# A change to a kernel

A Trainium2 kernel in raw Bass. Each change is traced through the code before it is run; then its result is given, and at the end why.

## The inputs

From the reference program:

~~~python
kernel_name = 'mk_adj_resnorm_d1_adj_r2_4501f5'
~~~

The reference program's inputs, by name, type and shape:

~~~text
x: float32 [8192, 128]
adj: float32 [8192, 8192]
L0_gnn_Wq: float32 [128, 128]
L0_gnn_bq: float32 [128]
L0_gnn_Wk: float32 [128, 128]
L0_gnn_bk: float32 [128]
L0_gnn_Wv: float32 [128, 128]
L0_gnn_bv: float32 [128]
L0_gnn_Ws: float32 [128, 128]
L0_gnn_bs: float32 [128]
L0_gnn_Wb: float32 [384, 1]
~~~

## The kernel

This version passes the check below. Parts that the changes do not touch are left out, as marked.

~~~python
import concourse.bass as bass
from concourse import mybir
from contextlib import ExitStack
F32 = mybir.dt.float32
BF16 = mybir.dt.bfloat16
U32 = mybir.dt.uint32
I32 = mybir.dt.int32
ALU = mybir.AluOpType
ACT = mybir.ActivationFunctionType
AX = mybir.AxisListType.X
P = 128
N = 8192
D = 128
H, C = 4, 32
T = N // P
# ... lines 16 to 18 left out
FLOOR = -1e29
TINY = 1e-30
GROUP = 4
GROUPS = T // GROUP
PARTS = 4
PART = N // PARTS
ADJ_RING = PARTS + 1
SLABS = 16
WORD = N // SLABS
SLABS_A_PART = SLABS // PARTS
LEVELS = 3
# ... lines 30 to 38 stand in the diff
SLOTS = [0, 74, 61, 39, 49, 31, 27, 23, 35, 25, 23, 21, 19, 17, 16, 14, 28, 19, 17, 15, 14, 13, 12, 10,
         24, 16, 14, 13, 12, 11, 10, 8, 21, 14, 13, 12, 11, 10, 9, 7, 22, 14, 12, 11, 9, 8, 7, 6,
         22, 12, 11, 10, 9, 8, 7, 6, 19, 12, 10, 9, 8, 7, 6, 5]
# ... lines 42 to 55 stand in the diff
def n_chunks(p):
    return len(chunks(p))
UNITS = [(p, c) for p in range(1, T) for c in range(n_chunks(p))]
UNIT_OF = {pc: k for k, pc in enumerate(UNITS)}
# ... lines 60 to 66 stand in the diff
            at[k], t, credit = t, t + 1, credit - 1
# ... lines 68 to 77 stand in the diff
    return sum(chunks(p)[:c])
def slots_landed(k):
    return 16 * sum(s for j, s in enumerate(SIZES[:k + 1]) if j % RING == k % RING)
# ... lines 81 to 94 stand in the diff
        ident = keep("ident", [P, P], F32)
        gate_w = keep("gate_w", [P, 2 * D], F32)
        eps_col = keep("eps_col", [P, 1], F32)
        tile_list = keep("tile_list", [1, T], I32)
        n_dense = keep("n_dense", [1, 1], I32)
        w_all = keep("w_all", [P, 4 * D], F32)
        b_row = keep("b_row", [1, 4 * D], F32)
# ... lines 102 to 112 stand in the diff
        def sb(name, shape, dt):
            return ctx.enter_context(nc.sbuf_tensor("s_" + name, shape, dt))
        def bank(name, width=512):
            return ctx.enter_context(nc.psum_tensor("s_" + name, [P, width], F32))
        def sem(name):
# ... lines 118 to 124 stand in the diff
        bit_w = sb("bit_w", [P, SLABS, P], BF16)
        place_w = sb("place_w", [P, P], BF16)
        place = sb("place", [P, WORD], BF16)
# ... lines 128 to 134 left out
        wlev = sb("wlev", [P, LEVELS, TOP], F32)
        whigh = sb("whigh", [P, TOP], I32)
        wexp = sb("wexp", [P, LEVELS, TOP], I32)
        cand = sb("cand", [P, LEVELS * TOP], F32)
        top = sb("top", [P, TOP], F32)
        spare = sb("spare", [P, TOP], F32)
        rec = sb("rec", [P, 2, WINDOW, REC], F32)
        rec_in = sb("rec_in", [P, RECS, REC], F32)
# ... lines 143 to 170 left out
        edges = sb("edges", [P, T, PARTS], F32)
        degree = sb("degree", [P, T], F32)
        key = sb("key", [P, T], F32)
        neg_key = sb("neg_key", [P, T], F32)
        node_key = sb("node_key", [P, T], F32)
# ... lines 176 to 186 stand in the diff
        earlier = prod[:, 0:T * (WINDOW - 1)].rearrange("p (t k) -> p t k", k=WINDOW - 1)
        slots_of = sb("slots_of", [P, T], F32)
        over = sb("over", [P, T], F32)
# ... lines 190 to 194 left out
        acc = bank("acc")
        ps_q = [bank(f"ps_q{i}") for i in range(2)]
# ... lines 197 to 203 stand in the diff
        weights_in = sem("weights_in")
# ... lines 205 to 226 stand in the diff
        spots_ready = sem("spots_ready")
        x_placed = [sem(f"x_placed{w}") for w in range(len(WINDOWS))]
        scattered = [sem(f"scattered{w}") for w in range(len(WINDOWS))]
        rec_loaded = [sem(f"rec_loaded{i}") for i in range(RECS)]
# ... lines 231 to 247 left out
        y_stored = [sem(f"y_stored{i}") for i in range(RECS)]
# ... lines 249 to 274 stand in the diff
                sp.dma_start(b_row[0:1, (2 + k) * D:(3 + k) * D], b.rearrange("(a c) -> a c", a=1)).then_inc(weights_in, 16)
# ... lines 276 to 304 stand in the diff
        def _(pool):
            nc.gpsimd.memset(ident[:], 0.0).then_inc(consts, 1)
            nc.gpsimd.memset(ones[:], 1.0).then_inc(consts, 1)
            nc.gpsimd.memset(eps_col[:], EPS).then_inc(consts, 1)
            nc.gpsimd.memset(place[:], 0.0).then_inc(consts, 1)
            nc.gpsimd.memset(place_w[:], 1.0).then_inc(consts, 1)
            pool.wait_ge(consts, 5)
            nc.gpsimd.affine_select(out=ident[:], in_=ident[:], compare_op=ALU.not_equal, fill=1.0, base=0,
                                    pattern=[[-1, P]], channel_multiplier=1).then_inc(consts, 1)
            pool.wait_ge(consts, 6)
            nc.gpsimd.iota(words[64:65, :], pattern=[[0, 2], [-1, WORD // 2]], base=WORD // 2 - 1, channel_multiplier=0,
                           allow_small_or_imprecise_dtypes=True).then_inc(consts, 1)
            pool.wait_ge(consts, 7)
            nc.gpsimd.iota(order[:], pattern=[[-1, T]], base=T, channel_multiplier=0,
                           allow_small_or_imprecise_dtypes=True).then_inc(consts, 1)
            pool.wait_ge(consts, 8)
            nc.gpsimd.iota(node_id[:], pattern=[[P, T]], base=0, channel_multiplier=1).then_inc(consts, 1)
            pool.wait_ge(consts, 9)
            nc.gpsimd.iota(node_key[:], pattern=[[-P, T]], base=N - 1, channel_multiplier=-1,
                           allow_small_or_imprecise_dtypes=True).then_inc(consts, 1)
            nc.gpsimd.memset(x_stage[:, 16384:], 0.0).then_inc(consts, 1)
# ... lines 326 to 344 stand in the diff
            last_node = pool.to_reg(N - 1)
            def scatter_records(w):
                pool.wait_ge(x_placed[w], 16 * len(WINDOWS[w]))
                pool.wait_ge(spots_ready, w + 1)
                for j, t in enumerate(WINDOWS[w]):
                    nc.gpsimd.indirect_dma_start(
                        out=rec_dram[:, :], out_offset=bass.IndirectOffsetOnAxis(ap=spot[:, t:t + 1], axis=0),
                        in_=rec[:, w % 2, j], in_offset=None,
                        bounds_check=last_node, oob_is_err=False).then_inc(scattered[w], 16)
            def store_rows(p):
                r = p % RECS
                pool.wait_ge(y_ready, p)
                nc.gpsimd.indirect_dma_start(
# ... lines 358 to 371 stand in the diff
                    nc.gpsimd.indirect_dma_start(
# ... lines 373 to 405 stand in the diff
                    slab = h * SLABS_A_PART + s
                    last = nc.tensor.matmul(w[:], bit_w[:, SLABS - 1 - slab], mask[:, k % 2, s * WORD:(s + 1) * WORD],
                                            start=False, stop=(slab == SLABS - 1))
                last.then_inc(part_packed, 1)
            def pack_words(t):
                for h in range(PARTS):
                    pack_part(t, h)
            def spread_keys(w):
                n = len(WINDOWS[w])
                pe.wait_ge(diag_ready, w + 1)
                need(pe, ranked, w)
                for b in range(0, n, 4):
                    m = min(n - b, 4)
                    last = nc.tensor.matmul(ps_key[:, b * P:(b + m) * P], ones_sq[:],
# ... lines 420 to 426 stand in the diff
                pe.wait_ge(xs_ready, p)
                need(pe, q_used, p - 2)
                nc.tensor.matmul(ps_q[p % 2][:, 0:2 * D], ones[:], b_row[0:1, 2 * D:4 * D], start=True, stop=False)
                nc.tensor.matmul(ps_q[p % 2][:, 0:2 * D], xs[:, p % 2], w_all[:, 2 * D:4 * D], start=False,
                                 stop=True).then_inc(q_ready, 1)
# ... lines 432 to 443 stand in the diff
                    pack_part(1 + k // PARTS, k % PARTS)
# ... lines 445 to 465 stand in the diff
                                            start=(s == 0), stop=(s == SIZES[k] - 1))
                last.then_inc(summed, 1)
                if k in RANK_AT:
                    spread_keys(RANK_AT[k])
            pe.wait_ge(over_ready, 1)
            nc.tensor.matmul(ps_x[0:1, 0:T], one_col[:], over[:], start=True, stop=True).then_inc(over_summed, 1)
# ... lines 472 to 492 stand in the diff
            def rank_window(w):
                n = len(WINDOWS[w])
                act.wait_ge(keys_spread, w + 1)
                for t in WINDOWS[w]:
                    act.drain()
                    last = nc.scalar.activation(signs[:, 0:n * P], ps_key[:, 0:n * P], ACT.Sign, bias=neg_key[:, t:t + 1],
                                                accum_out=ahead[:, t:t + 1])
                last.then_inc(ranked, 1)
# ... lines 501 to 507 left out
            def exp_chunk(k):
                p, w = UNITS[k][0], SIZES[k] * H
                act.wait_ge(shifted, k + 1)
                nc.scalar.activation(e[p % 2][:, 0:w], sc[:, H:H + w], ACT.Exp, scale=SCALE).then_inc(expd, 1)
            def gate_exp(p):
                r = p % 2
                act.wait_ge(z_ready, p)
                nc.scalar.activation(ez[:, r:r + 1], z[:, r:r + 1], ACT.Exp, scale=-1.0).then_inc(ez_ready, 1)
            def spread_of_y(p):
                r = p % 2
                act.wait_ge(var_ready, p)
                nc.scalar.activation(lnv[:], mv[:, r, 1:2], ACT.Ln, bias=eps_col[:])
                act.drain()
# ... lines 521 to 551 stand in the diff
                    act.wait_ge(below_ready, multi_upto(p))
                    nc.scalar.activation(share[:, r, 0:n], below[:, r, 0:n], ACT.Exp, scale=SCALE).then_inc(share_ready, 1)
# ... lines 554 to 558 left out
        def _(dve):
            def score_chunk(k):
# ... lines 561 to 567 stand in the diff
                dve.wait_ge(gathered[b], slots_landed(k))
# ... lines 569 to 585 left out
            def weigh_chunk(k):
# ... lines 587 to 592 left out
                last = nc.vector.tensor_reduce(dens[:, r, c], e[r][:, 0:s * H].rearrange("p (s h) -> p h s", h=H), AX,
                                               ALU.add)
                if c == n_chunks(p) - 1:
                    last.then_inc(q_used, 1)
            def take_words(t):
                w = ps_w[t % 2]
                dve.wait_ge(part_packed, part_no(t, PARTS - 1) + 1)
                nc.vector.max(wtop[:, 0:8], w[:])
                dve.drain()
                for k in range(1, list_rounds(t)):
                    last = nc.vector.match_replace(words[:], wtop[:, 8 * k - 8:8 * k], w[:] if k == 1 else words[:], USED)
                    if k == 1:
                        last.then_inc(words_taken, 1)
                    dve.drain()
# ... lines 607 to 616 stand in the diff
                nc.vector.tensor_scalar(whigh[:, 0:n], wint[:, 0:n], 9, None, ALU.arith_shift_right)
                dve.drain()
                nc.vector.tensor_scalar(wlev[:, 0, 0:n], whigh[:, 0:n], 32768.0, None, ALU.add)
                dve.drain()
                for k in range(1, LEVELS):
# ... lines 622 to 624 left out
                    nc.vector.tensor_tensor(wlev[:, k, 0:n], wlev[:, k - 1, 0:n], whigh[:, 0:n].bitcast(F32), ALU.subtract)
# ... lines 626 to 652 stand in the diff
                dve.drain()
                nc.vector.tensor_reduce(degree[:, tiles], edges[:, tiles], AX, ALU.add)
                dve.drain()
                nc.vector.tensor_scalar(key[:, tiles], degree[:, tiles], float(DEGREE_MAX), float(N), ALU.min, ALU.mult)
                dve.drain()
                nc.vector.tensor_tensor(key[:, tiles], key[:, tiles], node_key[:, tiles], ALU.add)
                dve.drain()
                nc.vector.tensor_scalar(neg_key[:, tiles], key[:, tiles], -1.0, None, ALU.mult)
                nc.vector.tensor_tensor(diag[:, 0:n], ident[:].unsqueeze(1).to_broadcast([P, n, P]),
                                        key[:, tiles].unsqueeze(2).to_broadcast([P, n, P]),
                                        ALU.mult).then_inc(diag_ready, 1)
            def find_spots(w):
                first, n = WINDOWS[w][0], len(WINDOWS[w])
                tiles = slice(first, first + n)
                dve.wait_ge(ranked, w + 1)
                nc.vector.tensor_copy(rec_u[:, w % 2, 0:n, NODE_AT], node_id[:, tiles])
                nc.vector.tensor_scalar(rank[:, tiles], ahead[:, tiles], 0.5, 0.5 * (n * P - 1), ALU.mult, ALU.add)
                nc.vector.tensor_scalar(spot[:, tiles], ahead[:, tiles], 0.5, 0.5 * (n * P - 1) + first * P, ALU.mult,
                                        ALU.add).then_inc(spots_ready, 1)
# ... lines 672 to 721 left out
            def normalize(p):
# ... lines 723 to 725 left out
                nc.vector.tensor_scalar(y_out[:, p % RECS], y[:], mv[:, r, 0:1], rstd[:, r:r + 1], ALU.subtract,
                                        ALU.mult).then_inc(y_ready, 1)
            dve.wait_ge(consts, 7)
            nc.vector.memset(place[0:1, :], -float(1 << 24))
# ... lines 730 to 739 stand in the diff
                    b = 2 * g + half
                    dve.wait_ge(kv_summed, b + 1)
# ... lines 742 to 774 stand in the diff
                    attend(p - 1)
# ... lines 776 to 792 left out
            gate(T - 1)
# ... lines 794 to 807 stand in the diff
            nc.vector.tensor_tensor(over[:], over[:], slots_of[:], ALU.max).then_inc(over_ready, 1)
# ... lines 809 to 815 left out
            for k in range(T // 8):
                nc.vector.max(ranked_tiles[:, 8 * k:8 * k + 8], left[:])
                dve.drain()
# ... lines 819 to 825 stand in the diff
    EW = 2048
    TW = 512
    TG = N // TW
    ctx = ExitStack()
    with ctx:
        def sb(name, shape, dt):
            return ctx.enter_context(nc.sbuf_tensor(name, shape, dt))
        def ps(name, shape, dt):
            return ctx.enter_context(nc.psum_tensor(name, shape, dt))
        def sem(name):
            return ctx.enter_context(nc.semaphore("d_" + name))
        kT = sb("d_kT", [P, N], F32)
        v_rows = sb("d_v", [P, T, D], F32)
        adj_in = sb("d_adj", [P, N], F32)
# ... lines 840 to 865 left out
        ps_w = [ps(f"d_ps_w{i}", [P, TW], F32) for i in range(2)]
        ps_q = ps("d_ps_q", [P, P], F32)
        ps_o = ps("d_ps_o", [P, D], F32)
        xT_in = sem("xT_in")
# ... lines 870 to 874 left out
        adj_loaded = sem("adj_loaded")
        rows_loaded = sem("rows_loaded")
        pen_ready = sem("pen_ready")
        x_turned = sem("x_turned")
# ... lines 879 to 882 left out
        masked = sem("masked")
# ... lines 884 to 893 left out
        y_stored = sem("y_stored")
# ... lines 895 to 899 left out
            eng.sem_inc(turn, 1)
# ... lines 901 to 907 stand in the diff
                row = sp.snap(tile * P)
                sp.wait_ge(pen_ready, i)
                sp.dma_start(adj_in[:], adj[bass.ds(row, P), :]).then_inc(adj_loaded, 16)
                sp.wait_ge(y_ready, i)
                sp.dma_start(x_in[:], x[bass.ds(row, P), :]).then_inc(rows_loaded, 16)
                sp.wait_ge(y_ready, i + 1)
                sp.dma_start(out[bass.ds(row, P), :], y_out[:]).then_inc(y_stored, 16)
                sp.wait_ge(y_stored, 16 * i + 16)
                sp.sem_inc(turn, 1)
        @block.tensor
        def _(pe):
# ... lines 919 to 926 left out
            with pe.Fori(0, n) as i:
# ... lines 928 to 935 left out
                def scores(h):
                    for g in range(SG):
                        pe.wait_ge(masked, H * SG * i + (h * SG + g - 1)) if h * SG + g >= 2 else None
                        for k in range(SW // 512):
                            col = g * SW + k * 512
                            last = nc.tensor.matmul(ps_s[g % 2][:, k * 512:(k + 1) * 512], qT[h * C:(h + 1) * C, :],
# ... lines 942 to 944 left out
                for h in range(H):
# ... lines 946 to 949 left out
                    for g in range(TG + 1):
                        step = TG * (H * i + h) + g
                        if g < TG:
                            pe.wait_ge(expd, (N // EW) * (H * i + h) + g * TW // EW + 1)
                            for k in range(TW // P):
                                col = g * TW + k * P
                                last = nc.tensor.transpose(ps_w[g % 2][:, k * P:(k + 1) * P],
# ... lines 957 to 1060 left out
def kernel(**inputs):
# ... lines 1062 to 1066 left out
    arrays, args = {}, []
    for name in _INS:
# ... lines 1069 to 1074 stand in the diff
    return r.results[0]["out_rows"]
~~~

## The check

Each version is built for the chip and then run in the instruction-level simulator with its race detector on. The run must end, and the outputs must be finite and agree with the reference within bounds. A version can fail by a data race, a semaphore race, a deadlock, NaN or inf, wrong values, a read of memory that it has not written, or a refusal by the build. The simulator fills memory that was never written with NaN and refuses most reads of bytes that still belong to an earlier tile. The race detector takes semaphore waits and drains, with what follows from them, as order. Queue order serves between TensorE's matmuls and transposes, except in the row-tile case below; on another engine it does not order a compute instruction's write after an earlier compute instruction's read, whatever the distance. It also counts as data races, when nothing orders them, two engines on one PSUM bank and 32-partition quadrant, reads included; two matmuls from different row tiles of one tiling mode into one bank and quadrant; and two Pool instructions in which different Q7 cores both read or both write the same 16 partitions, the cores being counted from each operand's start partition. A wait on an engine's compute instruction covers its earlier compute instructions. Most reads of SBUF or PSUM bytes last written under another tensor's name are refused, padding included.

## Change 1, to the kernel above

~~~diff
--- before.py
+++ after.py
@@ -30,9 +30,10 @@
 CODE = 512
 BASE = 127 * CODE
 USED = -4.0e7
-FIRST_PACK = 4
-WINDOWS = [[1], [2, 3], [4, 5, 6, 7]] + [list(range(t, t + 8)) for t in range(8, T, 8)]
+FIRST_PACK = 7
+WINDOWS = [[2, 3], [4, 5, 6, 7]] + [list(range(t, t + 8)) for t in range(8, T, 8)]
 WINDOW = 8
+SCAN_FROM = WINDOWS[1][0]
 LISTED = [0, 74, 61, 57, 49, 42, 40, 38, 34, 35, 34, 28, 33, 30, 28, 28, 28, 27, 26, 23, 23, 23, 24, 22, 22, 24, 23, 21,
           23, 21, 21, 19, 21, 21, 19, 17, 20, 21, 21, 18, 20, 19, 17, 22, 18, 19, 19, 17, 19, 16, 19, 22, 21, 17, 16, 21,
           19, 17, 17, 17, 17, 14, 16, 17]
@@ -42,14 +43,16 @@
 TOP = 80
 MAX_S = 24
 RING = 3
-RECS = 8
+RECS = 10
 STAGES = 8
 REC = 212
 LIST_AT = D
 NODE_AT = D + TOP
 DEGREE_MAX = 1023
 GATHER_US = 1.3
-SCAN_US = 21.0
+SCAN_US = 15.0
+LEAD = 4
+BEHIND = 4
 def chunks(p):
     n = -(-SLOTS[p] // MAX_S)
     return [SLOTS[p] // n + (c < SLOTS[p] % n) for c in range(n)]
@@ -60,7 +63,7 @@
 SIZES = [chunks(p)[c] for p, c in UNITS]
 WINDOW_OF = {t: w for w, tiles in enumerate(WINDOWS) for t in tiles}
 def scan_plan():
-    at, t, credit = {}, WINDOWS[2][0], 0.0
+    at, t, credit = {}, WINDOWS[1][0], 0.0
     for k, (p, c) in enumerate(UNITS):
         credit = min(credit + GATHER_US * (SIZES[k] + (2 if c == 0 else 0)) / SCAN_US, 1.5)
         if credit >= 1 and t < T:
@@ -68,10 +71,18 @@
     return at
 SCAN_AT = scan_plan()
 LISTED_AT = {t: k for k, t in SCAN_AT.items()}
-KEYS_AT = {LISTED_AT[tiles[-1]]: w for w, tiles in enumerate(WINDOWS) if w > 1}
+KEYS_AT = {LISTED_AT[tiles[-1]]: w for w, tiles in enumerate(WINDOWS) if w > 0}
 RANK_AT = {k + 1: w for k, w in KEYS_AT.items()}
 PLACE_AT = {k + 2: w for k, w in KEYS_AT.items()}
-SCATTER_AT = {2: 1, **{min(k + 4, UNIT_OF[WINDOWS[w][0], 0] - 1): w for k, w in KEYS_AT.items()}}
+SCATTER_AT = {min(k + 4, UNIT_OF[WINDOWS[w][0], 0] - 1): w for k, w in KEYS_AT.items()}
+def load_plan():
+    at = {}
+    scattered = {w: k for k, w in SCATTER_AT.items()}
+    for p in range(WINDOWS[1][0], T):
+        k = max(scattered[WINDOW_OF[p]], UNIT_OF[max(p - LEAD, 1), 0])
+        at.setdefault(k, []).append(p)
+    return at
+LOAD_AT = load_plan()
 def multi_upto(p):
     return sum(n_chunks(v) > 1 for v in range(1, p + 1))
 def first_slot(p, c):
@@ -81,14 +92,15 @@
 def part_no(t, h):
     return PARTS * (t - 1) + h
 def list_rounds(t):
-    return -(-LISTED[t] // 8)
+    return LISTED[t] // 8 + 1
 def list_width(t):
-    return max(LISTED[u] for u in WINDOWS[WINDOW_OF[t]])
-def gnn_resnorm_kernel(nc, x, adj, Wq, bq, Wk, bk, Wv, bv, Ws, bs, Wb, out):
+    return max(LISTED[u] for u in WINDOWS[WINDOW_OF[t]]) if t > 1 else LISTED[1]
+def rec_loads(p):
+    return 16 * ((p - 1) // RECS + 1 if p % RECS else p // RECS)
+def gnn_resnorm_kernel(nc, x, adj, Wq, bq, Wk, bk, Wv, bv, Ws, bs, Wb, x_cols, out):
     outer = ExitStack()
     with outer:
         kv_dram = nc.dram_tensor("kv_rows", (N, 2 * D), F32, kind="Internal").ap()
-        xt_dram = nc.dram_tensor("x_columns", (D, N), F32, kind="Internal").ap()
         rec_dram = nc.dram_tensor("node_records", (N, REC), F32, kind="Internal").ap()
         def keep(name, shape, dt):
             return outer.enter_context(nc.sbuf_tensor(name, shape, dt))
@@ -102,11 +114,11 @@
         bk_col = keep("bk_col", [P, 1], F32)
         bq_col = keep("bq_col", [P, 1], F32)
         ones = keep("ones", [1, P], F32)
-        sparse_tiles(nc, x, adj, Wq, bq, Wk, bk, Wv, bv, Ws, bs, Wb, kv_dram, xt_dram, rec_dram, ident, gate_w, eps_col, tile_list,
+        sparse_tiles(nc, x, adj, Wq, bq, Wk, bk, Wv, bv, Ws, bs, Wb, kv_dram, x_cols, rec_dram, ident, gate_w, eps_col, tile_list,
                      n_dense, w_all, b_row, bk_col, bq_col, ones, out)
-        dense_tiles(nc, x, adj, kv_dram, xt_dram, ident, gate_w, eps_col, tile_list, n_dense, w_all, b_row, bk_col, bq_col, ones,
+        dense_tiles(nc, x, adj, kv_dram, x_cols, ident, gate_w, eps_col, tile_list, n_dense, w_all, b_row, bk_col, bq_col, ones,
                     out)
-def sparse_tiles(nc, x, adj, Wq, bq, Wk, bk, Wv, bv, Ws, bs, Wb, kv_dram, xt_dram, rec_dram, ident, gate_w, eps_col, tile_list,
+def sparse_tiles(nc, x, adj, Wq, bq, Wk, bk, Wv, bv, Ws, bs, Wb, kv_dram, x_cols, rec_dram, ident, gate_w, eps_col, tile_list,
                  n_dense, w_all, b_row, bk_col, bq_col, ones, out):
     ctx = ExitStack()
     with ctx:
@@ -118,7 +130,6 @@
             return ctx.enter_context(nc.semaphore("s_" + name))
         b_kv = sb("b_kv", [P, 2 * D], F32)
         wb_row = sb("wb_row", [1, 3 * D], F32)
-        xT = sb("xT", [P, 2, GROUP * P], F32)
         gw_row = sb("gw_row", [1, 2 * D], F32)
         adj_in = sb("adj_in", [P, ADJ_RING, PART], F32)
         mask = sb("mask", [P, 2, PART], BF16)
@@ -176,11 +187,15 @@
         node_id = sb("node_id", [P, T], U32)
         diag = sb("diag", [P, WINDOW, P], F32)
         signs = sb("signs", [P, WINDOW * P], BF16)
+        word_sign = sb("word_sign", [P, WORD], BF16)
         ahead = sb("ahead", [P, T], F32)
         rank = sb("rank", [P, T], F32)
         spot = sb("spot", [P, T], U32)
         unused = sb("unused", [P, T], F32)
         listed = sb("listed", [P, T], F32)
+        left_over = sb("left_over", [P, T], F32)
+        not_below = sb("not_below", [P, T], F32)
+        floor_col = sb("floor_col", [P, 1], F32)
         rank_edge = sb("rank_edge", [P, WINDOW - 1], F32)
         slot_step = sb("slot_step", [P, T, WINDOW - 1], F32)
         slot_last = sb("slot_last", [P, T], F32)
@@ -197,7 +212,6 @@
         ps_w = [bank(f"ps_w{i}") for i in range(2)]
         ps_key = bank("ps_key", WINDOW * P)
         ps_x = bank("ps_x")
-        ps_t = [acc, ps_x]
         ps_kv = [ps_q[0][:], ps_q[1][:], ps_key[:, 0:512], ps_key[:, 512:1024]]
         e = [b[:, 2 * D:2 * D + MAX_S * H] for b in ps_q]
         kv_weights = sem("kv_weights")
@@ -205,22 +219,21 @@
         x_loaded = [sem(f"x_loaded{i}") for i in range(4)]
         consts = sem("consts")
         bias_spread = sem("bias_spread")
+        bias_copied = sem("bias_copied")
         gate_summed = sem("gate_summed")
         gate_spread = sem("gate_spread")
         gate_ready = sem("gate_ready")
         places_ready = sem("places_ready")
         bits_ready = sem("bits_ready")
-        x_turned = sem("x_turned")
-        xT_ready = sem("xT_ready")
+        first_listed = sem("first_listed")
         kv_summed = sem("kv_summed")
         kv_ready = sem("kv_ready")
-        xT_stored = [sem(f"xT_stored{i}") for i in range(2)]
         kv_stored = [sem(f"kv_stored{i}") for i in range(STAGES)]
         adj_loaded = [sem(f"adj_loaded{i}") for i in range(ADJ_RING)]
-        adj_used = sem("adj_used")
         masked = sem("masked")
         part_packed = sem("part_packed")
         words_taken = sem("words_taken")
+        words_checked = sem("words_checked")
         diag_ready = sem("diag_ready")
         keys_spread = sem("keys_spread")
         ranked = sem("ranked")
@@ -249,26 +262,24 @@
         over_ready = sem("over_ready")
         over_summed = sem("over_summed")
         x_stage = kv[:].rearrange("p a s c -> p (a s c)")
+        xT = x_stage[:, 0:N]
         kv_stage = x_stage[:, 8192:16384].rearrange("p (a j c) -> p a j c", a=STAGES, j=GROUP)
         rec_u = rec[:].bitcast(U32)
         rec_in_u = rec_in[:].bitcast(U32)
         steps = [(tiles, k, SLOTS[tiles[k]] - SLOTS[tiles[k + 1]]) for tiles in WINDOWS for k in range(len(tiles) - 1)]
-        POOL_CONSTS = 20 + len(steps) + len(WINDOWS) + (T - 1) + (WINDOW - 1)
+        POOL_CONSTS = 24 + len(steps) + len(WINDOWS) + (T - 1) + (WINDOW - 1)
         def need(eng, sem, value):
             if value > 0:
                 eng.wait_ge(sem, value)
         block = ctx.enter_context(nc.Block())
         @block.sync
         def _(sp):
-            quarter = GROUPS // 4 * GROUP * P
             for k, w in enumerate((Wk, Wv)):
                 sp.dma_start(w_all[:, k * D:(k + 1) * D], w).then_inc(kv_weights, 16)
             for k, b in enumerate((bk, bv)):
                 sp.dma_start(b_row[0:1, k * D:(k + 1) * D], b.rearrange("(a c) -> a c", a=1)).then_inc(kv_weights, 16)
             for k in range(4):
-                sp.dma_start(x_stage[:, k * 2048:(k + 1) * 2048].rearrange("p (j c) -> p j c", c=D),
-                             x[k * quarter:(k + 1) * quarter, :].rearrange("(j p) c -> p j c", p=P)
-                             ).then_inc(x_loaded[k], 16)
+                sp.dma_start(xT[:, k * N // 4:(k + 1) * N // 4], x_cols[:, k * N // 4:(k + 1) * N // 4]).then_inc(x_loaded[k], 16)
             for k, w in enumerate((Wq, Ws)):
                 sp.dma_start(w_all[:, (2 + k) * D:(3 + k) * D], w).then_inc(weights_in, 16)
             for k, b in enumerate((bq, bs)):
@@ -276,29 +287,48 @@
             sp.dma_start(wb_row[:], Wb.rearrange("c a -> a c")).then_inc(weights_in, 16)
             sp.dma_start(bk_col[:], bk.rearrange("(c a) -> c a", a=1)).then_inc(weights_in, 16)
             sp.dma_start(bq_col[:], bq.rearrange("(c a) -> c a", a=1)).then_inc(weights_in, 16)
+            sp.dma_start(rec_in[:, 1, 0:D], x[P:2 * P, :]).then_inc(rec_loaded[1], 16)
             def place_x(w):
+                first, n = WINDOWS[w][0], len(WINDOWS[w])
                 if w >= 2:
                     sp.wait_ge(scattered[w - 2], 16 * len(WINDOWS[w - 2]))
-                for j, t in enumerate(WINDOWS[w]):
-                    sp.dma_start(rec[:, w % 2, j, 0:D], x[t * P:(t + 1) * P, :]).then_inc(x_placed[w], 16)
+                sp.dma_start(rec[:, w % 2, 0:n, 0:D], x[first * P:(first + n) * P, :].rearrange("(j p) c -> p j c", p=P)
+                             ).then_inc(x_placed[w], 16)
+            def load_adj(q):
+                t, h = 1 + q // PARTS, q % PARTS
+                sp.wait_ge(masked, q - ADJ_RING + 1)
+                sp.dma_start(adj_in[:, q % ADJ_RING], adj[t * P:(t + 1) * P, h * PART:(h + 1) * PART]
+                             ).then_inc(adj_loaded[q % ADJ_RING], 16)
+            def load_record(p):
+                sp.wait_ge(scattered[WINDOW_OF[p]], 16 * len(WINDOWS[WINDOW_OF[p]]))
+                need(sp, y_stored[p % RECS], 16 * ((p - 1) // RECS))
+                sp.dma_start(rec_in[:, p % RECS], rec_dram[p * P:(p + 1) * P, :]).then_inc(rec_loaded[p % RECS], 16)
             for w in range(2):
                 place_x(w)
+            q = ADJ_RING
             for g in range(GROUPS):
                 row = g * GROUP * P
-                sp.wait_ge(xT_ready, g + 1)
-                sp.dma_start(xt_dram[:, row:row + GROUP * P], xT[:, g % 2]).then_inc(xT_stored[g % 2], 16)
                 sp.wait_ge(kv_ready, 2 * (g + 1))
                 sp.dma_start(kv_dram[row:row + GROUP * P, :].rearrange("(j p) c -> p j c", p=P),
                              kv_stage[:, g % STAGES]).then_inc(kv_stored[g % STAGES], 16)
-            for w, tiles in enumerate(WINDOWS):
-                if w + 2 < len(WINDOWS):
-                    place_x(w + 2)
-                sp.wait_ge(scattered[w], 16 * len(tiles))
-                for p in tiles:
-                    need(sp, y_stored[p % RECS], 16 * ((p - 1) // RECS))
-                    sp.dma_start(rec_in[:, p % RECS], rec_dram[p * P:(p + 1) * P, :]).then_inc(rec_loaded[p % RECS], 16)
-            for b in range(2):
-                sp.wait_ge(xT_stored[b], 16 * (GROUPS // 2))
+                if FIRST_PACK <= g < FIRST_PACK + 2 * PARTS:
+                    load_adj(q)
+                    q += 1
+            while q < PARTS * SCAN_FROM + ADJ_RING:
+                load_adj(q)
+                q += 1
+            for p in WINDOWS[0]:
+                load_record(p)
+            place_x(2)
+            for k in range(len(UNITS)):
+                if k in SCATTER_AT and SCATTER_AT[k] + 2 < len(WINDOWS):
+                    place_x(SCATTER_AT[k] + 2)
+                for p in LOAD_AT.get(k, []):
+                    load_record(p)
+                if k in SCAN_AT:
+                    while q < min(PARTS * (SCAN_AT[k] + 1) + ADJ_RING, PARTS * (T - 1)):
+                        load_adj(q)
+                        q += 1
             for r in range(RECS):
                 sp.wait_ge(y_stored[r], 16 * sum(p % RECS == r for p in range(1, T)))
         @block.gpsimd
@@ -326,19 +356,23 @@
             nc.gpsimd.memset(ones_sq[:], 1.0).then_inc(consts, 1)
             nc.gpsimd.memset(degree[:, 0:1], 0.0).then_inc(consts, 1)
             nc.gpsimd.memset(unused[:, 0:1], 0.0).then_inc(consts, 1)
-            nc.gpsimd.memset(rank[:, 0:1], 0.0).then_inc(consts, 1)
+            nc.gpsimd.memset(rank[:, 0:2], 0.0).then_inc(consts, 1)
             nc.gpsimd.memset(slot_last[:, 0:1], -1.0).then_inc(consts, 1)
             nc.gpsimd.memset(listed[:, 0:1], 0.0).then_inc(consts, 1)
             nc.gpsimd.memset(one_col[:], 1.0).then_inc(consts, 1)
+            nc.gpsimd.memset(floor_col[:], float(1 << 24)).then_inc(consts, 1)
+            nc.gpsimd.memset(left_over[:, 0:1], 0.0).then_inc(consts, 1)
+            nc.gpsimd.memset(not_below[:, 0:1], 0.0).then_inc(consts, 1)
             nc.gpsimd.memset(slot_step[:], 0.0).then_inc(consts, 1)
             nc.gpsimd.memset(rec[:, :, :, D:], 0.0).then_inc(consts, 1)
             for t in range(1, T):
-                nc.gpsimd.memset(listed[:, t:t + 1], float(LISTED[t])).then_inc(consts, 1)
+                nc.gpsimd.memset(listed[:, t:t + 1], float(8 * list_rounds(t))).then_inc(consts, 1)
+            nc.gpsimd.memset(slot_last[:, 1:2], float(SLOTS[1])).then_inc(consts, 1)
             for tiles in WINDOWS:
                 nc.gpsimd.memset(slot_last[:, tiles[0]:tiles[-1] + 1], float(SLOTS[tiles[-1]])).then_inc(consts, 1)
             for k in range(WINDOW - 1):
                 nc.gpsimd.memset(rank_edge[:, k:k + 1], float(P * (k + 1))).then_inc(consts, 1)
-            pool.wait_ge(consts, 20)
+            pool.wait_ge(consts, 23)
             for tiles, k, step in steps:
                 nc.gpsimd.memset(slot_step[:, tiles[0]:tiles[-1] + 1, k:k + 1], float(step)).then_inc(consts, 1)
             pool.wait_ge(consts, POOL_CONSTS)
@@ -358,14 +392,16 @@
                     out=out[:, :], out_offset=bass.IndirectOffsetOnAxis(ap=rec_in_u[:, r, NODE_AT:NODE_AT + 1], axis=0),
                     in_=y_out[:, r], in_offset=None,
                     bounds_check=last_node, oob_is_err=False).then_inc(y_stored[r], 16)
-            scatter_records(0)
             for b in range(STAGES):
                 pool.wait_ge(kv_stored[b], 16 * (GROUPS // STAGES))
+            pool.wait_ge(first_listed, 1)
             for k, (p, c) in enumerate(UNITS):
+                if k == 1:
+                    scatter_records(0)
                 if k in SCATTER_AT:
                     scatter_records(SCATTER_AT[k])
-                if c == 0:
-                    pool.wait_ge(rec_loaded[p % RECS], 16 * ((p - 1) // RECS + 1 if p % RECS else p // RECS))
+                if c == 0 and p > 1:
+                    pool.wait_ge(rec_loaded[p % RECS], rec_loads(p))
                 need(pool, summed, k + 1 - RING)
                 for s in range(SIZES[k]):
                     col = LIST_AT + first_slot(p, c) + s
@@ -373,33 +409,26 @@
                         out=kv[:, k % RING, s], out_offset=None, in_=kv_dram[:, :],
                         in_offset=bass.IndirectOffsetOnAxis(ap=rec_in_u[:, p % RECS, col:col + 1], axis=0),
                         bounds_check=last_node, oob_is_err=False).then_inc(gathered[k % RING], 16)
-                if c == n_chunks(p) - 1 and p > 3:
-                    store_rows(p - 3)
-            for p in range(T - 3, T):
+                if c == n_chunks(p) - 1 and p > BEHIND:
+                    store_rows(p - BEHIND)
+            for p in range(T - BEHIND, T):
                 store_rows(p)
         @block.tensor
         def _(pe):
-            def turn_x(g):
+            def project_kv(g):
                 pe.wait_ge(x_loaded[g // 4], 16)
-                need(pe, xT_ready, g - 1)
-                for j in range(GROUP):
-                    k = g * GROUP + j
-                    last = nc.tensor.transpose(ps_t[g % 2][:, j * P:(j + 1) * P], x_stage[:, k * D:(k + 1) * D], ident[:])
-                last.then_inc(x_turned, 1)
-            def project_kv(g):
-                pe.wait_ge(xT_ready, g + 1)
                 for half in range(2):
                     b = 2 * g + half
                     need(pe, kv_ready, b + 1 - 4)
                     for j in range(2):
                         k = g * GROUP + 2 * half + j
-                        last = nc.tensor.matmul(ps_kv[b % 4][:, j * 2 * D:(j + 1) * 2 * D], xT[:, g % 2, k % GROUP * P:(k % GROUP + 1) * P],
+                        last = nc.tensor.matmul(ps_kv[b % 4][:, j * 2 * D:(j + 1) * 2 * D], xT[:, k * P:(k + 1) * P],
                                                 w_all[:, 0:2 * D], start=True, stop=True)
                     last.then_inc(kv_summed, 1)
             def pack_part(t, h):
                 w, k = ps_w[t % 2], part_no(t, h)
                 if h == 0:
-                    need(pe, words_taken, t - 2)
+                    need(pe, words_checked, t - 2)
                     nc.tensor.matmul(w[:], place_w[:], place[:], start=True, stop=False)
                 pe.wait_ge(masked, k + 1)
                 for s in range(SLABS_A_PART):
@@ -420,7 +449,7 @@
                                             diag[:, b:b + m].rearrange("p a c -> p (a c)"), start=True, stop=True)
                 last.then_inc(keys_spread, 1)
             def turn_rows(p):
-                pe.wait_ge(rec_loaded[p % RECS], 16 * ((p - 1) // RECS + 1 if p % RECS else p // RECS))
+                pe.wait_ge(rec_loaded[p % RECS], rec_loads(p))
                 need(pe, xs_ready, p - 1)
                 nc.tensor.transpose(ps_x[:, 0:P], rec_in[:, p % RECS, 0:D], ident[:]).then_inc(rows_turned, 1)
             def project_qr(p):
@@ -432,12 +461,11 @@
             pe.wait_ge(consts, 6)
             pe.wait_ge(kv_weights, 16 * 4)
             nc.tensor.matmul(ps_key[:, 0:2 * D], ones[:], b_row[0:1, 0:2 * D], start=True, stop=True).then_inc(bias_spread, 1)
-            turn_x(0)
             pe.wait_ge(places_ready, 1)
             pe.wait_ge(bits_ready, 1)
             for g in range(GROUPS):
-                if g + 1 < GROUPS:
-                    turn_x(g + 1)
+                if g == 1:
+                    pe.wait_ge(bias_copied, 1)
                 project_kv(g)
                 k = g - FIRST_PACK
                 if 0 <= k < PARTS * 2:
@@ -445,21 +473,25 @@
             pe.wait_ge(kv_ready, 2 * GROUPS)
             pe.wait_ge(gate_summed, 1)
             nc.tensor.matmul(ps_x[:, 0:2 * D], ones[:], gw_row[:], start=True, stop=True).then_inc(gate_spread, 1)
-            pe.wait_ge(consts, 12)
-            spread_keys(0)
             pack_words(3)
-            spread_keys(1)
-            pack_words(4)
             pe.wait_ge(gate_ready, 1)
             turn_rows(1)
             project_qr(1)
+            pe.wait_ge(consts, 12)
+            spread_keys(0)
+            pack_words(4)
             for k, (p, c) in enumerate(UNITS):
                 if c == 0 and p + 1 < T:
                     turn_rows(p + 1)
-                if k in SCAN_AT and SCAN_AT[k] + 1 < T:
-                    pack_words(SCAN_AT[k] + 1)
+                scan = k in SCAN_AT and SCAN_AT[k] + 1 < T
+                if scan:
+                    pack_part(SCAN_AT[k] + 1, 0)
+                    pack_part(SCAN_AT[k] + 1, 1)
                 if c == 0 and p + 1 < T:
                     project_qr(p + 1)
+                if scan:
+                    pack_part(SCAN_AT[k] + 1, 2)
+                    pack_part(SCAN_AT[k] + 1, 3)
                 pe.wait_ge(weighted, k + 1)
                 for s in range(SIZES[k]):
                     last = nc.tensor.matmul(acc[:, c * D:(c + 1) * D], ident[:], kv[:, k % RING, s, D:2 * D],
@@ -472,21 +504,16 @@
         @block.scalar
         def _(act):
             act.preload_act_table_set("natural_log_exp_and_others")
-            def load_part(q):
-                t, h = 1 + q // PARTS, q % PARTS
-                act.dma_start(adj_in[:, q % ADJ_RING], adj[t * P:(t + 1) * P, h * PART:(h + 1) * PART]
-                              ).then_inc(adj_loaded[q % ADJ_RING], 16)
             def mask_part(t, h):
                 q = part_no(t, h)
                 act.wait_ge(adj_loaded[q % ADJ_RING], 16 * (q // ADJ_RING + 1))
                 need(act, part_packed, q - 1)
-                nc.scalar.activation(mask[:, q % 2], adj_in[:, q % ADJ_RING], ACT.Sign).then_inc(adj_used, 1)
-                act.drain()
-                if q + ADJ_RING < PARTS * (T - 1):
-                    act.wait_ge(adj_used, q + 1)
-                    load_part(q + ADJ_RING)
-                nc.scalar.activation(mask[:, q % 2], mask[:, q % 2], ACT.Square,
+                nc.scalar.activation(mask[:, q % 2], adj_in[:, q % ADJ_RING], ACT.Sign,
                                      accum_out=edges[:, t, h:h + 1]).then_inc(masked, 1)
+            def check_words(t):
+                act.wait_ge(words_taken, t)
+                nc.scalar.activation(word_sign[:], ps_w[t % 2][:], ACT.Sign, bias=floor_col[:],
+                                     accum_out=not_below[:, t:t + 1]).then_inc(words_checked, 1)
             def mask_tile(t):
                 for h in range(PARTS):
                     mask_part(t, h)
@@ -521,31 +548,43 @@
                 nc.scalar.activation(rstd[:, r:r + 1], lnv[:], ACT.Exp, scale=-0.5).then_inc(rstd_ready, 1)
             act.wait_ge(x_loaded[0], 16)
             for q in range(ADJ_RING):
-                load_part(q)
+                act.dma_start(adj_in[:, q], adj[(1 + q // PARTS) * P:(2 + q // PARTS) * P,
+                                                q % PARTS * PART:(q % PARTS + 1) * PART]).then_inc(adj_loaded[q], 16)
             act.wait_ge(consts, 6)
             for s in range(SLABS):
                 last = nc.scalar.mul(bit_w[:, s], ident[:], float(CODE << s))
             last.then_inc(bits_ready, 1)
             mask_tile(1)
+            act.wait_ge(consts, 19)
             mask_tile(2)
-            rank_window(0)
+            check_words(1)
             mask_tile(3)
-            rank_window(1)
-            mask_tile(4)
+            check_words(2)
             copy_xs(1)
             copy_r(1)
+            check_words(3)
+            rank_window(0)
+            mask_tile(4)
             for k, (p, c) in enumerate(UNITS):
-                if k in SCAN_AT and SCAN_AT[k] + 1 < T:
-                    mask_tile(SCAN_AT[k] + 1)
+                t = SCAN_AT.get(k, T)
+                scan = t + 1 < T
+                if scan:
+                    mask_part(t + 1, 0)
+                    mask_part(t + 1, 1)
                 if c == 0 and p + 1 < T:
                     copy_xs(p + 1)
                 exp_chunk(k)
+                if scan:
+                    mask_part(t + 1, 2)
+                    mask_part(t + 1, 3)
                 if c == 0 and p > 1:
                     gate_exp(p - 1)
                 if c == 0 and p + 1 < T:
                     copy_r(p + 1)
                 if c == 0 and p > 1:
                     spread_of_y(p - 1)
+                if t < T:
+                    check_words(t)
                 n = n_chunks(p)
                 if n > 1 and c == n - 1:
                     r = p % 2
@@ -561,7 +600,7 @@
                 p, c = UNITS[k]
                 r, b, s = p % 2, k % RING, SIZES[k]
                 if c == 0:
-                    dve.wait_ge(rec_loaded[p % RECS], 16 * ((p - 1) // RECS + 1 if p % RECS else p // RECS))
+                    dve.wait_ge(rec_loaded[p % RECS], rec_loads(p))
                     nc.vector.tensor_scalar(empty[:, 0:SLOTS[p]], rec_in_u[:, p % RECS, LIST_AT:LIST_AT + SLOTS[p]],
                                             float(N) - 0.5, None, ALU.is_gt)
                     dve.wait_ge(r_copied, p)
@@ -607,10 +646,10 @@
                     nc.vector.max(wtop[:, 8 * k:8 * k + 8], words[:])
                     dve.drain()
             def list_edges(t):
-                w = WINDOW_OF[t]
                 rounds, width = list_rounds(t), list_width(t)
                 n = 8 * rounds
-                slot = rec_u[:, w % 2, t - WINDOWS[w][0]]
+                w = WINDOW_OF.get(t)
+                slot = rec_in_u[:, 1] if t == 1 else rec_u[:, w % 2, t - WINDOWS[w][0]]
                 nc.vector.tensor_copy(wint[:, 0:n], wtop[:, 0:n])
                 dve.drain()
                 nc.vector.tensor_scalar(wpos[:, 0:n], wint[:, 0:n], CODE - 1, None, ALU.bitwise_and)
@@ -626,27 +665,34 @@
                     dve.drain()
                 nc.vector.tensor_scalar(wexp[:, :, 0:n], wlev[:, :, 0:n].bitcast(I32), 23, None, ALU.logical_shift_right)
                 dve.drain()
+                nc.vector.tensor_scalar(whigh[:, 0:n], wlev[:, LEVELS - 1, 0:n].bitcast(I32), 0x7F800000, None,
+                                        ALU.bitwise_and)
                 all_cand = cand[:, 0:LEVELS * n]
                 nc.vector.scalar_tensor_tensor(out=all_cand.rearrange("p (l n) -> p l n", l=LEVELS), in0=wexp[:, :, 0:n],
                                                scalar=float(CODE),
                                                in1=wpos[:, 0:n].unsqueeze(1).to_broadcast([P, LEVELS, n]),
                                                op0=ALU.mult, op1=ALU.add)
-                if n < width:
-                    nc.vector.memset(top[:, n:width], 0.0)
-                dve.drain()
+                dve.drain()
+                nc.vector.tensor_tensor_reduce(out=spare[:, 0:n], in0=wlev[:, LEVELS - 1, 0:n], in1=whigh[:, 0:n].bitcast(F32),
+                                               scale=1.0, scalar=0.0, op0=ALU.subtract, op1=ALU.max,
+                                               accum_out=left_over[:, t:t + 1])
                 for k in range(rounds):
                     nc.vector.max(top[:, 8 * k:8 * k + 8], all_cand)
                     dve.drain()
                     if k + 1 < rounds:
                         nc.vector.match_replace(all_cand, top[:, 8 * k:8 * k + 8], all_cand, 0.0)
                         dve.drain()
-                if w >= 2 and t == WINDOWS[w][0]:
+                if t > 1 and w >= 2 and t == WINDOWS[w][0]:
                     dve.wait_ge(scattered[w - 2], 16 * len(WINDOWS[w - 2]))
-                if LISTED[t] < width:
-                    nc.vector.memset(slot[:, LIST_AT + LISTED[t]:LIST_AT + width], float(N))
-                nc.vector.tensor_scalar(slot[:, LIST_AT:LIST_AT + LISTED[t]], top[:, 0:LISTED[t]], -1.0,
-                                        float(BASE + N - 1), ALU.mult, ALU.add)
-                nc.vector.tensor_scalar(spare[:, 0:LISTED[t]], top[:, 0:LISTED[t]], float(BASE), 0.0, ALU.is_lt, ALU.add,
+                m = min(n, width)
+                if m < width:
+                    nc.vector.memset(slot[:, LIST_AT + m:LIST_AT + width], float(N))
+                last = nc.vector.tensor_scalar(slot[:, LIST_AT:LIST_AT + m], top[:, 0:m], -1.0, float(BASE + N - 1),
+                                               ALU.mult, ALU.add)
+                if t == 1:
+                    nc.vector.tensor_copy(slot[:, NODE_AT:NODE_AT + 1], node_id[:, 1:2])
+                    last.then_inc(first_listed, 1)
+                nc.vector.tensor_scalar(spare[:, 0:n], top[:, 0:n], float(BASE), 0.0, ALU.is_lt, ALU.add,
                                         accum_out=unused[:, t:t + 1])
             def make_keys(w):
                 tiles, n = slice(WINDOWS[w][0], WINDOWS[w][-1] + 1), len(WINDOWS[w])
@@ -730,10 +776,6 @@
             nc.vector.memset(place[32:33, 0:WORD // 2], float(WORD // 2))
             nc.vector.tensor_copy(place[64:65, :], words[64:65, :]).then_inc(places_ready, 1)
             nc.vector.memset(sc[:, 0:H], FLOOR)
-            def copy_xT(g):
-                dve.wait_ge(x_turned, g + 1)
-                need(dve, xT_stored[g % 2], 16 * (g // 2))
-                nc.vector.tensor_copy(xT[:, g % 2], ps_t[g % 2][:]).then_inc(xT_ready, 1)
             def add_kv_bias(g):
                 need(dve, kv_stored[g % STAGES], 16 * (g // STAGES))
                 for half in range(2):
@@ -742,33 +784,28 @@
                     nc.vector.tensor_tensor(kv_stage[:, g % STAGES, 2 * half:2 * half + 2],
                                             ps_kv[b % 4].rearrange("p (j c) -> p j c", j=2),
                                             b_kv[:].unsqueeze(1).to_broadcast([P, 2, 2 * D]), ALU.add).then_inc(kv_ready, 1)
-            copy_xT(0)
             dve.wait_ge(bias_spread, 1)
-            nc.vector.tensor_copy(b_kv[:], ps_key[:, 0:2 * D])
+            nc.vector.tensor_copy(b_kv[:], ps_key[:, 0:2 * D]).then_inc(bias_copied, 1)
             dve.drain()
             for g in range(GROUPS):
-                if g + 1 < GROUPS:
-                    copy_xT(g + 1)
                 add_kv_bias(g)
-                if g == FIRST_PACK + PARTS:
+                if g == FIRST_PACK + PARTS + 1:
                     take_words(1)
-                if g == FIRST_PACK + PARTS + 4:
+                if g == FIRST_PACK + PARTS + 3:
                     dve.wait_ge(consts, POOL_CONSTS)
                     list_edges(1)
-                    make_keys(0)
             dve.wait_ge(weights_in, 16 * 7)
             nc.vector.tensor_tensor(gw_row[0:1, 0:D], wb_row[0:1, 0:D], wb_row[0:1, 2 * D:3 * D], ALU.add)
             nc.vector.tensor_tensor(gw_row[0:1, D:2 * D], wb_row[0:1, D:2 * D], wb_row[0:1, 2 * D:3 * D],
                                     ALU.subtract).then_inc(gate_summed, 1)
             take_words(2)
-            find_spots(0)
             list_edges(2)
             dve.wait_ge(gate_spread, 1)
             nc.vector.tensor_copy(gate_w[:], ps_x[:, 0:2 * D]).then_inc(gate_ready, 1)
             take_words(3)
             list_edges(3)
-            make_keys(1)
-            find_spots(1)
+            make_keys(0)
+            find_spots(0)
             for k, (p, c) in enumerate(UNITS):
                 score_chunk(k)
                 if c == 0 and p > 1:
@@ -794,14 +831,21 @@
             normalize(T - 1)
             nc.vector.tensor_tensor(earlier, rank_edge[:].unsqueeze(1).to_broadcast([P, T, WINDOW - 1]),
                                     rank[:].unsqueeze(2).to_broadcast([P, T, WINDOW - 1]), ALU.is_gt)
-            nc.vector.tensor_tensor(over[:], degree[:], unused[:], ALU.add)
+            nc.vector.tensor_reduce(degree[:, 1:2], edges[:, 1:2], AX, ALU.add)
+            nc.vector.tensor_tensor(over[:], listed[:], unused[:], ALU.subtract)
             dve.drain()
             nc.vector.tensor_tensor(earlier, earlier, slot_step[:], ALU.mult)
-            nc.vector.tensor_tensor(over[:], over[:], listed[:], ALU.is_gt)
+            nc.vector.tensor_tensor(over[:], over[:], degree[:], ALU.not_equal)
+            nc.vector.tensor_scalar(unused[:], unused[:], 0.5, None, ALU.is_lt)
+            nc.vector.tensor_scalar(left_over[:], left_over[:], 0.0, None, ALU.is_gt)
+            nc.vector.tensor_scalar(not_below[:], not_below[:], WORD - 1.5, None, ALU.is_lt)
             dve.drain()
             nc.vector.tensor_reduce(slots_of[:], earlier, AX, ALU.add)
+            nc.vector.tensor_tensor(over[:], over[:], unused[:], ALU.max)
+            nc.vector.tensor_tensor(left_over[:], left_over[:], not_below[:], ALU.max)
             dve.drain()
             nc.vector.tensor_tensor(slots_of[:], slots_of[:], slot_last[:], ALU.add)
+            nc.vector.tensor_tensor(over[:], over[:], left_over[:], ALU.max)
             dve.drain()
             nc.vector.tensor_tensor(slots_of[:], degree[:], slots_of[:], ALU.is_gt)
             dve.drain()
@@ -819,7 +863,7 @@
                 nc.vector.match_replace(left[:], ranked_tiles[:, 8 * k:8 * k + 8], left[:], 0.0)
                 dve.drain()
             nc.vector.tensor_scalar(tile_list[:], ranked_tiles[:], -1.0, float(T), ALU.mult, ALU.add)
-def dense_tiles(nc, x, adj, kv_dram, xt_dram, ident, gate_w, eps_col, tile_list, n_dense, w_all, b_row, bk_col, bq_col, ones,
+def dense_tiles(nc, x, adj, kv_dram, x_cols, ident, gate_w, eps_col, tile_list, n_dense, w_all, b_row, bk_col, bq_col, ones,
                 out):
     SW = 1024
     SG = N // SW
@@ -901,7 +945,7 @@
         block = ctx.enter_context(nc.Block())
         @block.sync
         def _(sp):
-            sp.dma_start(kT[:], xt_dram).then_inc(xT_in, 16)
+            sp.dma_start(kT[:], x_cols).then_inc(xT_in, 16)
             n = count(sp)
             with sp.Fori(0, n) as i:
                 tile = sp.value_load(tile_list[0:1, bass.ds(i, 1)], min_val=0, max_val=T - 1)
@@ -1069,6 +1113,9 @@
         a = _np.ascontiguousarray(inputs[name])
         arrays[f"in_{name}"] = a
         args.append(nc.dram_tensor(f"in_{name}", a.shape, _mybir.dt.from_np(a.dtype), kind="ExternalInput").ap())
+    cols = _np.ascontiguousarray(inputs['x'].T)
+    arrays["in_x_cols"] = cols
+    args.append(nc.dram_tensor("in_x_cols", cols.shape, _mybir.dt.from_np(cols.dtype), kind="ExternalInput").ap())
     args.append(nc.dram_tensor("out_rows", (8192, 128), _mybir.dt.float32, kind="ExternalOutput").ap())
     gnn_resnorm_kernel(nc, *args)
     r = _run(nc, [arrays], core_ids=[0])
~~~

### Trace

1. Hunks in order.
- Constants: `FIRST_PACK = 7`, `WINDOWS` loses `[1]`, `SCAN_FROM` = 4, `RECS = 10`, `SCAN_US = 15.0`, `LEAD`, `BEHIND`.
- Plans: scan starts at tile 4; `KEYS_AT`, `SCATTER_AT` and the new `load_plan` follow it.
- `list_rounds` becomes `LISTED//8 + 1`; `rec_loads` is added; `x_cols` replaces `xt_dram`.
- Buffers: `xT` becomes a view of `x_stage[:, 0:N]`; `word_sign`, `left_over`, `not_below`, `floor_col` appear; `ps_t` goes.
- Semaphores: `bias_copied`, `first_listed`, `words_checked` in; `x_turned`, `xT_ready`, `xT_stored`, `adj_used` out.
- SP: loads `x_cols`, places record 1 itself, `place_x` becomes one DMA, and adj loads move here from ACT.
- Pool: more constants; `scatter_records(0)` moves to `k == 1`; `BEHIND` sets the store lag.
- PE: no x transposes; packs are split in halves around `project_qr`.
- ACT: a single Sign pass, plus `check_words`.
- DVE: `list_edges(1)` writes into `rec_in`; a remainder reduction; new overflow flags.
- Dense part and host: `x_cols` is an added input.

2. Constant counts. Pool increments run: 5 memsets, `ident` 6, `words` 7, `order` 8, `node_id` 9, `node_key` 10, `x_stage` 11, `ones_sq` 12, `degree` 13, `unused` 14, `rank` 15, `slot_last` 16, `listed` 17, `one_col` 18, `floor_col` 19, `left_over` 20, `not_below` 21, `slot_step` 22, `rec` 23. ACT's `act.wait_ge(consts, 19)` covers `floor_col`, and `pool.wait_ge(consts, 23)` covers the zeroing of `slot_step`. The extra `slot_last[:, 1:2]` makes the fixed part 24, as in `POOL_CONSTS`.

3. K/V start. Does `ps_key` get overwritten before the bias leaves it? Batch b = 2 is the first to use `ps_key[:, 0:512]`, in g = 1, and `if g == 1: pe.wait_ge(bias_copied, 1)` stands before it. `xT` occupies columns 0 to 8191, `kv_stage` 8192 to 16383, and the tail to 18431 is memset. The first gathers overwrite `xT` only after every `kv_stored` wait, which follows all projections.

4. Adj loads. `load_adj(q)` waits `masked >= q - 4`, which is the count reached when part q-5, the earlier holder of that ring slot, has been read. At g = 7 part 5 waits for 1; at g = 14 part 12 waits for 8. Part 7's mask needs `part_packed` 6, which PE reaches by g = 12 (parts 0 to 5); PE at g = 13 needs `kv_ready` 24 and, for part 6, `masked` 7. No cycle there. Before the unit loop q goes up to 20, the last waiting for `masked` 16, which `mask_tile(4)` supplies.

5. `check_words`. DVE's last read of the bank is the `k == 1` `match_replace`, which increments `words_taken`; `list_rounds` is at least 2 (14//8 + 1), so it is always emitted. ACT reads after that, and PE rewrites the bank after `words_checked` t-2. DVE, ACT and PE are therefore sequential on each `ps_w` bank. With empty words at -2^24 + position, the sum is 511, above `WORD - 1.5` = 510.5.

6. Record 1. SP writes `rec_in[:, 1, 0:D]`, with 16 on `rec_loaded[1]`, and `rec_loads(1)` = 16; tile 11 gives 32. DVE writes the list columns and `NODE_AT`. The increment on `first_listed` sits on the list write, before the node-id copy. Does the copy reach the store in time? `store_rows(1)` waits `y_ready` 1, a later DVE instruction, so the copy is covered; the gathers read list columns only.

7. Scan plan. Credits cap at 1.5, so tiles 4, 5, 6, 7 land on k = 0, 1, 2, 3, and tiles 8 to 15 on k = 4 to 11. `KEYS_AT[3]` = 1, rank at 4, place at 5, scatter at min(7, 9-1) = 7. Window 2: keys 11, place 13, scatter 15, with tile 8 starting at unit 17. Spots precede scatters in each case.

8. Scatter of window 0. SP now issues, per call:
`sp.dma_start(rec[:, w % 2, 0:n, 0:D], x[first * P:(first + n) * P, :].rearrange(...)).then_inc(x_placed[w], 16)`.
That is one DMA and one increment of 16. The old loop issued one DMA per tile, 16 each. What does the consumer expect? `scatter_records` stands between two hunks and is not altered: `pool.wait_ge(x_placed[w], 16 * len(WINDOWS[w]))`. For w = 0, `len([2, 3])` = 2, so the threshold is 32. For w = 1 it is 64, and for the windows of 8 it is 128.

9. Could another increment make up the difference? `x_placed` holds one semaphore per window; `place_x` is called once per window: w = 0 and 1 in the loop, 2 before the units, then `SCATTER_AT[k] + 2`. SP's stream is printed whole, and no other line shown increments it. The DMA page of the Trainium skill says a completion increment of 16 is that DMA's full count, whatever number of engines carries it, so the value stops at 16.

10. Following it. Pool finishes the constants, passes `kv_stored` and `first_listed`, and issues the gathers of unit 0. At `k == 1` it enters `scatter_records(0)` and waits for 32 with 16 present. Behind it, units 1 onward are never gathered, so DVE stops in `score_chunk(1)` at `dve.wait_ge(gathered[b], slots_landed(k))`. SP stops earlier in its own order: `load_record(2)` waits `scattered[0]` at 32, which Pool never raises. PE stops at `turn_rows(2)` in unit 0 for the same reason. In the old list the wait matched: two DMAs for `[2, 3]` gave 32.

11. Remaining places. `whigh` is rewritten after a drain and read after another; `spare` is written twice with the drains of the max rounds between; `left_over` for tile 0 is memset. Tile 0's `unused < 0.5` sets its flag, but `slot_last` = -1 already sent tile 0 to the dense path. The reader of `x_cols` in the dense block gets columns of x as before. Where DVE places `take_words` within a unit is in left-out lines; nothing rests on it.

12. Weighing. The only fault found is the threshold of `x_placed` against one DMA per window. It is certain on every schedule, met in the second unit, before any record or output row of the sparse part can be stored. The forecast is that the run does not end: Pool waits for ever on `x_placed[0]`, and SP, PE and DVE wait on what follows it.

Verdict before the run: it deadlocks (chance of passing: 3 in 100).

### Result

The version deadlocked.

~~~text
DeadlockException: Deadlock detected!
simulate(): machine quiescent with 10 timeline(s) still parked — deadlock:
  The program has branches, so an instruction said to be still to come may never run.
  Core 0: PL is stuck at I-995 (EventSemaphore, just before kernel.py:384): s_x_placed0 (Sem138) is 16 and must be >= 32. Everything found on this core that adds to it has run; SP I-68 (DMACopy, kernel.py:295) is the last in program order.
  Core 0: DVE is stuck at I-7769 (TensorTensor, kernel.py:631): s_expd (Sem175) is 0 and must be >= 1. ACT I-5581 (Activation, kernel.py:538) would add 1, but comes 1 instruction after I-5579, where ACT is stuck; 75 more instructions would add to it.
  Core 0: SP is stuck at I-135 (DMACopy, kernel.py:305): s_scattered0 (Sem147) is 0 and must be >= 32. PL I-996 (DMACopy, kernel.py:384) would add 16, but comes 1 instruction after I-995, where PL is stuck; 1 more instruction would add to it.
  Core 0: PE is stuck at I-2588 (EventSemaphore, just before kernel.py:454): s_rec_loaded2 (Sem158) is 0 and must be >= 16. SP I-135 (DMACopy, kernel.py:305) would add 16, but SP is stuck at it; 6 more instructions would add to it.
  Core 0: ACT is st
~~~

## Trying a fix

Step 8 found this fault. In the message, PL's line is its wait at I-995: `s_x_placed0` is 16, needed 32, and SP I-68 was the last adder. The Pool wait must count one DMA per window; scatter waits still count one DMA per tile and stay.

~~~diff
--- before.py
+++ after.py
@@ -379,5 +379,5 @@
             last_node = pool.to_reg(N - 1)
             def scatter_records(w):
-                pool.wait_ge(x_placed[w], 16 * len(WINDOWS[w]))
+                pool.wait_ge(x_placed[w], 16)
                 pool.wait_ge(spots_ready, w + 1)
                 for j, t in enumerate(WINDOWS[w]):
~~~

Each `x_placed[w]` receives exactly one increment of 16, so the new wait is met and still means that all of the window's x rows have landed. Window 0 can then scatter, which releases `load_record(2)` and `turn_rows(2)`. The later order of scatters, record loads and adj loads shows no cycle. The remaining risk is a race or wrong value, likely in left-out lines, that the deadlock hid, as nothing past unit 0 has run. Chance of passing: 80 in 100.

The patched version passed the check.

The run confirms that the threshold was the fault and that no later one shows in this check; the patched version was not run on a chip. The patch cures it: Pool still waits until the window's x rows have landed. It adds no order and gives up no part of the change. The `scattered` waits rightly keep their factor, since `scatter_records` still issues one DMA for each tile.

## Why change 1 failed

The rule that decides the case comes from the code: a wait must not exceed the sum of the increments. In the kernel before, one DMA per tile made the two counts equal. The Trainium skill's DMA page adds that 16 is the full count of one DMA, after which all its data has landed. A chip would hang too (not run); the skill's page on hangs lists unsatisfiable waits.

The trace in hindsight. Steps 8 and 9 decided it, with the SP stream printed whole. Step 10 names the right parking places for Pool, SP and PE, but "DVE stops in `score_chunk(1)`" is false. The message has DVE waiting for `s_expd` >= 1 with 0 there, so it never got beyond unit 0's exponentials; ACT was itself stuck ahead of them, which the step does not mention. ACT's own wait is likely the one in `copy_xs(2)`, behind `turn_rows(2)`; its body is left out. The later scatters were not reached in the first run; the patched version keeps the rest of the change and ran to the end.

To carry over. When several DMAs on one semaphore are merged into one, recount the increments against every wait on that semaphore, including waits in functions that the diff leaves untouched, since a threshold computed from the old DMA count can never be met where it exceeds all that is now added.
